# A change to a kernel

A Trainium2 kernel in raw Bass. Each change is traced through the code before it is run; then its result is given, and at the end why.

## The inputs

The reference program's inputs, by name, type and shape:

~~~text
x: float32 [8, 112, 512]
ctx_2048: float32 [8, 375, 512]
mask_BxSx4224_bf0: bool [8, 112, 1056]
L0_xattn_wq: float32 [512, 512]
L0_xattn_wk: float32 [512, 512]
L0_xattn_wv: float32 [512, 512]
L0_xattn_wo: float32 [512, 512]
L0_ffn_gate_weight: float32 [8, 512]
L0_ffn_gate_up_proj: float32 [8, 2048, 512]
L0_ffn_down_proj: float32 [8, 512, 1024]
~~~

## The kernel

This version passes the check below. Parts that the changes do not touch are left out, as marked.

~~~python
import concourse.bass as bass
from concourse import mybir
from contextlib import ExitStack
F32 = mybir.dt.float32
F32R = mybir.dt.float32r
BF16 = mybir.dt.bfloat16
I32 = mybir.dt.int32
U32 = mybir.dt.uint32
ACT = mybir.ActivationFunctionType
ALU = mybir.AluOpType
AX = mybir.AxisListType
NB = 8
S = 112
D = 512
KT = D // 128
C = 375
NEW = 0
CTX = S
KEYS = S + C
KP = KEYS + 1
CROWS = [128, 128, C - 256]
NE = 8
I = 1024
IT = I // 128
# ... lines 25 to 32 stand in the diff
EPS = 1e-5
PAIRS = NB // 2
ZW = 1028
UW = 2 * D + D
def build_kernel(nc, x, ctxt, wq, wk, wv, wo, gate_w, units, out):
    slots = nc.dram_tensor("slots", (ROWS, RW), F32, kind="Internal").ap()
    stack = ExitStack()
    with stack:
        def sem(name):
            return stack.enter_context(nc.semaphore(name))
        def pb(name):
            return stack.enter_context(nc.psum_tensor(name, [128, 512], F32))
        top = [(nc.sbuf_base + 63) // 64 * 64]
        def at(name, shape, dt, offset):
            return nc.alloc_sbuf_tensor_at(name, shape, dt, offset=offset)
        def size(shape, dt):
# ... lines 49 to 52 left out
        def sb(name, shape, dt):
            offset = top[0]
            top[0] += size(shape, dt)
            return at(name, shape, dt, offset)
        ident = sb("ident", [128, 128], F32)
        zero = sb("zero", [128, ZW], F32)
# ... lines 59 to 61 left out
        ebase = sb("ebase", [S, NE], F32)
        padid = sb("padid", [128, 2], F32)
        half = sb("half", [128, 8], F32)
        minus = sb("minus", [S, 1], F32)
        iotai = sb("iotai", [128, 24], I32)
        w_all = sb("w_all", [S, NB, 2], F32)
        row_all = sb("row_all", [S, NB, 2], I32)
# ... lines 69 to 72 left out
        aspare = sb("aspare", [1, 1], F32)
# ... lines 74 to 76 left out
        mr_all = sb("mr_all", [S, NB, 2], F32)
        ve_all = sb("ve_all", [S, NB], F32)
        mr = sb("mr", [S, 2, 2], F32)
        st2 = sb("st2", [S, 2, 6], F32)
        mv2 = sb("mv2", [S, 2, 2], F32)
        ve2 = sb("ve2", [S, 2, 1], F32)
        rs2 = sb("rs2", [S, 2, 1], F32)
        mx = sb("mx", [S, 2, 1], F32)
        nm = sb("nm", [S, 2, 1], F32)
        esum = sb("esum", [S, 2, 1], F32)
        rinv = sb("rinv", [S, 2, 1], F32)
        lgs = sb("lgs", [S, 2, 8], F32)
        mx8 = sb("mx8", [S, 2, 8], F32)
        ix8 = sb("ix8", [S, 2, 8], U32)
        ixf = sb("ixf", [S, 2, 2], F32)
        mask = sb("mask", [S, 2, 2, 8], F32)
# ... lines 93 to 102 stand in the diff
        dl = sb("dl", [S, 2, 1], F32)
        el = sb("el", [S, 2, 1], F32)
        el1 = sb("el1", [S, 2, 1], F32)
        wts = sb("wts", [S, 2, 2], F32)
        idx = [[sb(f"idx{a}{s}", [S, 1], I32) for s in range(2)] for a in range(2)]
        gwT = sb("gwT", [128, KT, NE], F32)
        o_xn2 = top[0]
        xn2_all = sb("xn2_all", [S, NB, D], F32)
        xr = [sb(f"xr{a}", [S, 2, RW], F32) for a in range(2)]
        o_w = top[0]
        wTh = [None] * 4
        wTl = [None] * 4
        for n in range(4):
            wTh[n] = sb(f"wTh{n}", [128, KT, D], F32R)
            wTl[n] = sb(f"wTl{n}", [128, KT, D], F32R)
        wnat = [at(f"wnat{n}", [128, KT, D], F32, o_xn2 + n * KT * D * 4) for n in range(2)]
        o_x = top[0]
        x_all = sb("x_all", [S, NB, D], F32)
# ... lines 121 to 151 left out
        GU = 8
# ... lines 153 to 155 left out
        hs = [at(f"hs{n}", [128, CAP], F32, o_s + 8256 + n * 1024) for n in range(2)]
        hf = [at(f"hf{n}", [128, CAP], F32, o_s + 10304 + n * 1024) for n in range(2)]
# ... lines 158 to 161 left out
        eh = [at(f"eh{n}", [128, KT, CAP], F32R, o_x + n * 8192) for n in range(2)]
        el_ = [at(f"el_{n}", [128, KT, CAP], F32R, o_x + n * 8192 + 4096) for n in range(2)]
        ys = at("ys", [128, 2, D], F32, o_e)
        hh = [at(f"hh{n}", [128, CAP], F32R, o_e + 4096 + n * 1024) for n in range(2)]
        hl = [at(f"hl{n}", [128, CAP], F32R, o_e + 6144 + n * 1024) for n in range(2)]
        T = [pb(f"T{n}") for n in range(3)]
        PJ = [pb(f"PJ{n}") for n in range(2)]
        SC = [pb(f"SC{n}") for n in range(2)]
        R = pb("R")
# ... lines 171 to 180 left out
        const_step = sem("const_step")
# ... lines 182 to 184 left out
        x_T, x_hi, x_lo = sem("x_T"), sem("x_hi"), sem("x_lo")
        pj, pj_hi, pj_lo = sem("pj"), sem("pj_hi"), sem("pj_lo")
        c_T, c_hi, c_lo = sem("c_T"), sem("c_hi"), sem("c_lo")
        v_hi, v_lo = sem("v_hi"), sem("v_lo")
        vn_mm, vn_hi, vn_lo = sem("vn_mm"), sem("vn_hi"), sem("vn_lo")
        scores, negmax, expd, sum_inv = sem("scores"), sem("negmax"), sem("expd"), sem("sum_inv")
        a_T, a_hi, a_lo = sem("a_T"), sem("a_hi"), sem("a_lo")
        attn, attn_out = sem("attn"), sem("attn_out")
        o_T, o_hi, o_lo = sem("o_T"), sem("o_hi"), sem("o_lo")
        wo_mm, x2_ok = sem("wo_mm"), sem("x2_ok")
        x2_stat, x2_rstd, x2_norm, x2_copy = sem("x2_stat"), sem("x2_rstd"), sem("x2_norm"), sem("x2_copy")
        x2_T, x2_Tok = sem("x2_T"), sem("x2_Tok")
        logits, masked, prefix, rows_ok = sem("logits"), sem("masked"), sem("prefix"), sem("rows_ok")
        gap_ready, gap_exp = sem("gap_ready"), sem("gap_exp")
        total, most_ok = sem("total"), sem("most_ok")
        vchain = sem("vchain")
# ... lines 201 to 208 stand in the diff
            for k in range(n):
                if within is not None and k == n // 2:
                    within()
                first = start and k == 0
                end = stop and k == n - 1
                nc.tensor.matmul(o, lh(k), rh(k), start=first, stop=False)
                nc.tensor.matmul(o, lh(k), rl(k), start=False, stop=False)
                last = nc.tensor.matmul(o, ll(k), rh(k), start=False, stop=end)
            return last
        def transposes(bank, blocks, rows=None):
            last = None
            for col, src, p, f in blocks:
                last = nc.tensor.transpose(bank[0:f, col:col + p], src, ident[0:p, 0:p])
            return last
        W0 = [T[0], T[1], T[2], SC[0]]
        def pe_w_rows(n, k, bank, rs):
# ... lines 225 to 252 left out
        def pe_scores(pe, a):
            hl_matmul(SC[a][0:S, 0:KP], lambda k: qTh[:, k, a * S:a * S + S], lambda k: qTl[:, k, a * S:a * S + S],
# ... lines 255 to 278 left out
        def pe_wo(pe, g, a, bank, within=None):
# ... lines 280 to 286 left out
        def pe_logits(pe, g, a, bank=R):
# ... lines 288 to 291 left out
            last.then_inc(logits, 1)
        def pe_prefix(pe, g, a):
            pe.wait_ge(masked, g + 1)
            o = R[0:S, 16 + 8 * a:24 + 8 * a]
            nc.tensor.matmul(o, tri[:, :], mboth[:, a, :], start=True, stop=False)
            nc.tensor.matmul(o, ones[:, :], msum[:, 1 - a, :], start=False, stop=True).then_inc(prefix, 1)
        u_in = [sem(f"u_in{n}") for n in range(NG)]
        xe_in = [sem(f"xe_in{n}") for n in range(2)]
        u_hi, u_lo = sem("u_hi"), sem("u_lo")
        e_T, e_hi, e_lo = sem("e_T"), sem("e_hi"), sem("e_lo")
        gu_mm, silu_ok, h_ok = sem("gu_mm"), sem("silu_ok"), sem("h_ok")
        y_mm, y_ok, yidx_ok = sem("y_mm"), sem("y_ok"), sem("yidx_ok")
        y_added, y_free = sem("y_added"), sem("y_free")
        o_zero, o_scat = sem("o_zero"), sem("o_scat")
        UB = 2 * IT
        LG = GU - 2
        def pe_eT(e, t, bank):
            transposes(bank, [(128 * k, xe[e][:, t, 128 * k:128 * k + 128], 128, 128)
                              for k in range(KT)]).then_inc(e_T, 1)
        def pe_gu(pe, it, u):
            e = u // IT
            pe.wait_ge(u_lo, it * UB + u + 1)
            if u % IT == 0:
                pe.wait_ge(e_lo, 2 * (2 * it + e) + 2)
            wh, wl = uh[u % GU], ul[u % GU]
            for w in range(2):
                last = hl_matmul(PJ[u % 2][:, w * CAP:(w + 1) * CAP],
                                 lambda k: wh[:, w * D + 128 * k:w * D + 128 * k + 128],
                                 lambda k: wl[:, w * D + 128 * k:w * D + 128 * k + 128],
                                 lambda k: eh[e][:, k, :], lambda k: el_[e][:, k, :], KT)
            last.then_inc(gu_mm, 1)
        def pe_down(pe, it, u):
            i = u % IT
            pe.wait_ge(h_ok, it * UB + u + 1)
            if u == IT:
                pe.wait_ge(y_ok, 4 * it + 2)
            b = u % 2
            wh, wl = uh[u % GU][:, 2 * D:UW], ul[u % GU][:, 2 * D:UW]
            for t in range(2):
                o = SC[t][:, :]
                s = slice(128 * t, 128 * t + 128)
                nc.tensor.matmul(o, hh[b][:, s], wh, start=i == 0, stop=False)
                nc.tensor.matmul(o, hh[b][:, s], wl, start=False, stop=False)
                last = nc.tensor.matmul(o, hl[b][:, s], wh, start=False, stop=i == IT - 1)
# ... lines 336 to 344 stand in the diff
                    if t == 0:
# ... lines 346 to 354 stand in the diff
            pe.wait_ge(wq_half, 16)
            for k in range(KT):
                pe_w_rows(0, k, W0[k], (0, 1))
            pe.wait_ge(w_in[0], 16)
            for k in range(KT):
                pe_w_rows(0, k, W0[k], (2, 3)).then_inc(w_T, 1)
            pe_xT(pe, 0, 0, SC[1])
            pe_xT(pe, 1, 1, R)
            pe.wait_ge(w_lo, 4)
            pe.wait_ge(x_lo, 2)
            pe_proj(pe, 0, 0, PJ[0])
            for k in range(KT):
                pe_w(pe, 1, k, W0[k])
            pe_proj(pe, 0, 1, PJ[1])
            pe.wait_ge(w_lo, 5)
            pe_w(pe, 2, 0, W0[0])
# ... lines 371 to 383 left out
            pe_cT(pe, 0, 0, 0, T[0])
            pe_w(pe, 3, 0, SC[1])
            pe.wait_ge(w_lo, 10)
            pe_cT(pe, 0, 0, 1, T[1])
            pe.wait_ge(w_lo, 11)
            pe_cT(pe, 0, 0, 2, T[2])
            pe.wait_ge(c_lo, 1)
            pe_cT(pe, 0, 0, 3, T[0])
# ... lines 392 to 397 left out
            pe_w(pe, 3, 2, SC[1])
            pe.wait_ge(ctx_in[1], 32)
            pe.wait_ge(c_lo, 2)
            pe_cT(pe, 1, 1, 0, T[1])
            pe.wait_ge(c_lo, 3)
            pe_cT(pe, 1, 1, 1, T[2])
# ... lines 404 to 408 left out
            pe_cT(pe, 1, 1, 2, T[0])
            pe.wait_ge(w_lo, 16)
            pe.wait_ge(c_lo, 5)
            pe_cT(pe, 1, 1, 3, T[1])
            def body(p, more):
# ... lines 414 to 416 left out
                pe_aT(pe, A, 0, T[0])
                pe.wait_ge(c_lo, 4 * B + 4)
                pe_scores(pe, 1)
                pe_attn(pe, A, 0, PJ[0], 2, lambda: pe_aT(pe, B, 1, T[1]))
                if more:
                    pe_xT(pe, NA, 0, T[2])
                    pe_xT(pe, NA + 1, 1, T[0])
                pe_attn(pe, B, 1, PJ[1], 0, lambda: pe_oT(pe, A, SC[0]))
                pe_wo(pe, A, 0, PJ[0], lambda: pe_oT(pe, B, SC[1]))
# ... lines 426 to 430 left out
                pe_x2T(pe, A, 0, T[1])
# ... lines 432 to 435 left out
                pe_x2T(pe, B, 1, T[2])
# ... lines 437 to 441 left out
                if more:
                    pe.wait_ge(ctx_in[0], 32 * p + 64)
                    pe_cT(pe, NA, 0, 0, T[0])
                    pe_cT(pe, NA, 0, 1, T[1])
                    pe.wait_ge(pj_lo, 4 * p + 6)
                    pe_proj(pe, p + 1, 3, PJ[1])
                    pe_cT(pe, NA, 0, 2, T[2])
                    pe.wait_ge(c_lo, 4 * NA + 1)
                    pe_cT(pe, NA, 0, 3, T[0])
                pe_prefix(pe, B, 1)
                if more:
# ... lines 453 to 455 left out
                    pe.wait_ge(c_lo, 4 * NA + 2)
                    pe_cT(pe, NA + 1, 1, 0, T[1])
                    pe.wait_ge(c_lo, 4 * NA + 3)
                    pe_cT(pe, NA + 1, 1, 1, T[2])
                    pe.wait_ge(pj_lo, 4 * p + 8)
                    pe.wait_ge(c_lo, 4 * NA + 4)
                    pe_scores(pe, 0)
                    pe_cT(pe, NA + 1, 1, 2, T[0])
                    pe.wait_ge(c_lo, 4 * NA + 5)
                    pe_cT(pe, NA + 1, 1, 3, T[1])
            with pe.Fori(0, PAIRS - 1) as p:
                body(p, True)
            body(PAIRS - 1, False)
            pe.wait_ge(rows_ok, NB)
            nc.tensor.matmul(PJ[0][0:S, 0:8], ones[:, :], msum[:, 1, :], start=True, stop=True).then_inc(total, 1)
            pe.wait_ge(xe_in[0], 16)
# ... lines 472 to 477 stand in the diff
            longest = pe.value_load(mosti[0:1, 0:1], min_val=0, max_val=TOK)
            with pe.If(longest > CAP):
                pe.wait_ge(y_ok, 2 * NE)
# ... lines 481 to 486 stand in the diff
        @block.scalar
        def _(act):
            def copy(o, i, s, n=1):
                nc.scalar.activation(o, i, ACT.Copy).then_inc(s, n)
            def hi_w(n, k, bank):
                act.wait_ge(w_T, 4 * n + k + 1)
                copy(wTh[n][:, k, :], bank[:, :], w_hi)
            def hi_x(g, a, bank):
                act.wait_ge(x_T, g + 1)
                copy(xTh[:, :, a * S:a * S + S], bank[:, 0:KT * S].rearrange("p (k t) -> p k t", k=KT), x_hi)
            def hi_pj(n, c, bank):
                act.wait_ge(pj, n)
                v = bank[:, 0:4 * S].rearrange("p (m t) -> p m t", m=2)
                m = 2 * (c % 2)
                if c < 2:
                    copy(qTh[:, m:m + 2, :], v, pj_hi)
                else:
                    copy(kTh[:, m:m + 2, :, 0:S], v.rearrange("p m (a t) -> p m a t", a=2), pj_hi)
            def hi_c(g, a, k):
                act.wait_ge(c_T, 4 * g + k + 1)
                copy(kTh[:, k, a, CTX:KEYS], T[(k + a) % 3][:, 0:C], c_hi)
# ... lines 508 to 514 left out
            def do_exp(g, a):
                act.wait_ge(negmax, g + 1)
                nc.scalar.activation(ex[a][:, 0:KEYS], SC[a][0:S, 0:KEYS], ACT.Exp, bias=nm[:, a, :],
# ... lines 518 to 521 left out
            def do_o(g, a, bank):
                act.wait_ge(attn, g + 1)
                act.wait_ge(sum_inv, g + 1)
                nc.scalar.activation(on[:, :], bank[0:S, :], ACT.Copy, scale=rinv[:, a, :]).then_inc(attn_out, 1)
# ... lines 526 to 540 left out
            hi_x(0, 0, SC[1])
# ... lines 542 to 553 left out
            hi_w(3, 0, SC[1])
# ... lines 555 to 559 left out
            hi_w(3, 2, SC[1])
# ... lines 561 to 566 left out
            def body(p, more):
# ... lines 568 to 570 left out
                hi_a(A, 0, T[0])
                do_exp(B, 1)
                hi_a(B, 1, T[1])
                do_o(A, 0, PJ[0])
                if more:
                    hi_x(NA, 0, T[2])
                    hi_x(NA + 1, 1, T[0])
                hi_o(A, 0, SC[0])
                do_o(B, 1, PJ[1])
                hi_o(B, 1, SC[1])
# ... lines 581 to 583 left out
                x2T_out(A, T[1])
# ... lines 585 to 588 left out
                x2T_out(B, T[2])
# ... lines 590 to 598 left out
                gap(B, 1)
                if more:
                    hi_v(0, p + 2)
                    hi_vn(NA, 0, PJ[0])
                    hi_c(NA + 1, 1, 0)
                    hi_c(NA + 1, 1, 1)
                    hi_v(1, p + 2)
                    hi_c(NA + 1, 1, 2)
                    hi_c(NA + 1, 1, 3)
            def hi_u(it, u):
                act.wait_ge(u_in[u % NG], 16 * (it * (UB // NG) + u // NG + 1))
                copy(uh[u % GU][:, :], ng[u % NG][:, :], u_hi)
            def hi_e(n, e, t, bank):
                act.wait_ge(e_T, n)
                copy(eh[e][:, :, 128 * t:128 * t + 128], bank[:, :].rearrange("p (k s) -> p k s", k=KT), e_hi)
            def y_out(it, e):
                act.wait_ge(y_free, 2 * it + e + 1)
                for t in range(2):
# ... lines 617 to 635 stand in the diff
            for u in range(NG):
                hi_u(0, u)
            hi_e(1, 0, 0, R)
# ... lines 639 to 644 stand in the diff
            act.wait_ge(most_ok, 1)
            longest = act.value_load(mosti[0:1, 0:1], min_val=0, max_val=TOK)
            with act.If(longest > CAP):
                for u in range(LG):
# ... lines 649 to 654 stand in the diff
        @block.vector
        def _(dve):
            v = nc.vector
            def lo(o, psum, hi, s):
                v.tensor_tensor(o, psum, hi.bitcast(F32), ALU.subtract).then_inc(s, 1)
            chain = [0, 0]
            def link(ins, plain=False):
                ins.then_inc(vchain, 1)
                chain[1] += 1
                dve.wait_ge(vchain, chain[0] + chain[1])
                if plain:
                    met()
            def met():
                v.memset(spare[0:1, 0:1], 0.0)
            def lo_w(n, k, bank):
                dve.wait_ge(w_hi, 4 * n + k + 1)
                lo(wTl[n][:, k, :], bank[:, :], wTh[n][:, k, :], w_lo)
            def stat_x(g, n, part):
                for b in range(g, g + n):
                    link(v.bn_stats(st[:, b % 2, :], x_all[:, b, :]), plain=True)
                    link(v.bn_aggr(mr_all[:, b, :], st[:, b % 2, :]))
                if part:
                    v.tensor_scalar(ve_all[:, part[0]:part[1]], mr_all[:, part[0]:part[1], 1], EPS, None, ALU.add)\
                        .then_inc(x_stat, 1)
            def norm_x(g, powers):
                dve.wait_ge(x_rstd, powers)
                link(v.tensor_copy(mr[:, :, :], mr_all[:, bass.ds(g, 2), :]))
                for a in range(2):
                    v.tensor_scalar(xn[a][:, :], x_all[:, g + a, :], mr[:, a, 0:1], mr[:, a, 1:2],
                                    ALU.subtract, ALU.mult).then_inc(x_norm, 1)
# ... lines 685 to 697 left out
            def lo_c(g, a, k):
                dve.wait_ge(c_hi, 4 * g + k + 1)
                lo(kTl[:, k, a, CTX:KEYS], T[(k + a) % 3][:, 0:C], kTh[:, k, a, CTX:KEYS], c_lo)
# ... lines 701 to 703 left out
            def do_max(g, a):
                dve.wait_ge(scores, g + 1)
                link(v.reduce_max(mx[:, a, :], SC[a][0:S, 0:KEYS], AX.X))
                v.tensor_scalar(nm[:, a, :], mx[:, a, :], -SCALE, None, ALU.mult).then_inc(negmax, 1)
# ... lines 708 to 716 left out
            def x2_stats(g, a, bank):
                dve.wait_ge(wo_mm, g + 1)
                v.tensor_tensor(x_all[:, g, :], bank[0:S, :], x_all[:, g, :], ALU.add).then_inc(x2_ok, 1)
                dve.wait_ge(x2_ok, g + 1)
                met()
                link(v.bn_stats(st2[:, a, :], x_all[:, g, :]), plain=True)
                link(v.bn_aggr(mv2[:, a, :], st2[:, a, :]))
                v.tensor_scalar(ve2[:, a, :], mv2[:, a, 1:2], EPS, None, ALU.add).then_inc(x2_stat, 1)
            def x2_norms(g, a, used):
                dve.wait_ge(x2_rstd, g + 1)
                dve.wait_ge(row_free[a], used)
                v.tensor_scalar(xr[a][:, 0, 0:D], x_all[:, g, :], mv2[:, a, 0:1], rs2[:, a, :],
                                ALU.subtract, ALU.mult).then_inc(x2_norm, 1)
            def topk(g, a, bank=R):
                dve.wait_ge(logits, g + 1)
                if a and bank is R:
                    dve.wait_ge(prefix, g)
                    v.tensor_copy(pos[:, 0, :], R[0:S, 16:24])
                link(v.tensor_copy(lgs[:, a, :], bank[0:S, 8 * a:8 * a + 8]), plain=True)
                link(v.max(mx8[:, a, :], lgs[:, a, :]), plain=True)
                link(v.max_index(ix8[:, a, :], mx8[:, a, :], lgs[:, a, :]))
                link(v.tensor_copy(ixf[:, a, :], ix8[:, a, 0:2]))
                v.tensor_scalar(mask[:, a, 0, :], iota8[:, :], ixf[:, a, 0:1], None, ALU.is_equal)
                link(v.tensor_scalar(mask[:, a, 1, :], iota8[:, :], ixf[:, a, 1:2], None, ALU.is_equal))
                v.tensor_tensor(mboth[:, a, :], mask[:, a, 0, :], mask[:, a, 1, :], ALU.add).then_inc(masked, 1)
                v.tensor_tensor(dl[:, a, :], mx8[:, a, 1:2], mx8[:, a, 0:1], ALU.subtract).then_inc(gap_ready, 1)
                dve.wait_ge(masked, g + 1)
                link(v.tensor_tensor(msum[:, a, :], msum[:, 1 - a, :], mboth[:, a, :], ALU.add))
            def rows(g, a):
# ... lines 746 to 757 stand in the diff
                v.tensor_copy(idx[a][0][:, :], rowf[:, a, 0:1])
                v.tensor_copy(idx[a][1][:, :], rowf[:, a, 1:2])
                v.tensor_copy(row_all[:, g, :], rowf[:, a, :]).then_inc(rows_ok, 1)
            dve.wait_ge(const_ready, 3)
            dve.wait_ge(x_in[0], 16)
            stat_x(0, 2, (0, 2))
            norm_x(0, 1)
            for k in range(KT):
                lo_w(0, k, W0[k])
            lo_x(0, 0, SC[1])
            lo_x(1, 1, R)
            lo_pj(1, 0, PJ[0])
            for k in range(KT):
                lo_w(1, k, W0[k])
            lo_pj(2, 1, PJ[1])
            lo_w(2, 0, W0[0])
# ... lines 774 to 783 left out
            lo_w(3, 0, SC[1])
# ... lines 785 to 789 left out
            lo_w(3, 2, SC[1])
# ... lines 791 to 796 left out
            stat_x(6, 2, (2, NB))
            def body(p, more):
# ... lines 799 to 801 left out
                lo_a(A, 0, T[0])
# ... lines 803 to 805 left out
                lo_a(B, 1, T[1])
                inv(B, 1)
                if more:
                    lo_x(NA, 0, T[2])
                    lo_x(NA + 1, 1, T[0])
                lo_o(A, 0, SC[0])
                lo_o(B, 1, SC[1])
# ... lines 813 to 836 left out
                else:
                    topk(A, 0)
                    dve.wait_ge(prefix, NB - 1)
                    link(v.tensor_copy(pos[:, 0, :], R[0:S, 16:24]))
# ... lines 841 to 843 left out
            def lo_u(it, u):
                dve.wait_ge(u_hi, it * UB + u + 1)
# ... lines 846 to 850 left out
            def experts(it, more=True):
                for u in range(UB):
                    e, i = u // IT, u % IT
                    b = u % 2
                    if i == 4:
                        link(v.scalar_tensor_tensor(yidt[:, e, :], xe[e][:, :, D + 1], 0.0, padid[:, :],
                                                    ALU.is_equal, ALU.mult))
                        v.scalar_tensor_tensor(yidx[:, e, :], xe[e][:, :, D + 1], -1.0, yidt[:, e, :],
                                               ALU.add, ALU.add).then_inc(yidx_ok, 1)
                    dve.wait_ge(silu_ok, it * UB + u + 1)
                    link(v.tensor_tensor(hf[b][:, :], PJ[b][:, CAP:2 * CAP], hs[b][:, :], ALU.mult))
                    link(v.tensor_copy(hh[b][:, :], hf[b][:, :]))
                    v.tensor_tensor(hl[b][:, :], hf[b][:, :], hh[b][:, :].bitcast(F32), ALU.subtract)\
                        .then_inc(h_ok, 1)
                    if more or u + LG < UB:
                        lo_u(it, u + LG)
                    if (i == 3 or i == 6) and (more or e == 0):
                        lo_e(2 * (2 * it + e + 1) + 1 + i // 6, (e + 1) % 2, i // 6, R)
            def looped(first, last, f):
                before = chain[0] + chain[1]
                per = LINKS[f.__name__]
                with dve.Fori(first, last) as p:
                    chain[0], chain[1] = before + (p - first) * per, 0
# ... lines 874 to 885 stand in the diff
            lo_e(2, 0, 1, SC[0])
            for u in range(NG, LG):
                lo_u(0, u)
            dve.wait_ge(most_ok, 1)
            looped(0, NE // 2 - 1, experts)
            experts(NE // 2 - 1, False)
            longest = dve.value_load(mosti[0:1, 0:1], min_val=0, max_val=TOK)
            with dve.If(longest > CAP):
                for u in range(LG):
                    lo_u(NE // 2, u)
                lo_e(2 * NE + 1, 0, 0, R)
                lo_e(2 * NE + 2, 0, 1, SC[0])
                looped(NE // 2, ROUNDS * NE // 2 - 1, experts)
                experts(ROUNDS * NE // 2 - 1, False)
        @block.gpsimd
        def _(pool):
            g_ = nc.gpsimd
            g_.memset(ident[:, :], 0.0).then_inc(const_step, 1)
            pool.wait_ge(const_step, 1)
            g_.affine_select(out=ident[:, :], in_=ident[:, :], compare_op=ALU.not_equal, fill=1.0, base=0,
                             pattern=[[-1, 128]], channel_multiplier=1).then_inc(const_ready, 1)
            g_.memset(half[:, :], -0.5).then_inc(const_step, 1)
            g_.memset(minus[:, :], -1.0).then_inc(const_step, 1)
            g_.memset(zero[:, :], 0.0).then_inc(const_step, 1)
            for a in range(2):
                g_.memset(kTh[:, :, a, KEYS:KP].bitcast(F32), 0.0).then_inc(const_step, 1)
                g_.memset(kTl[:, :, a, KEYS:KP].bitcast(F32), 0.0).then_inc(const_step, 1)
                g_.memset(ex[a][:, KEYS:512], 0.0).then_inc(const_step, 1)
            g_.memset(ones[:, :], 1.0).then_inc(const_step, 1)
# ... lines 915 to 921 stand in the diff
            pool.wait_ge(const_step, 17)
            g_.affine_select(out=tri[:, :], in_=tri[:, :], compare_op=ALU.is_gt, fill=0.0, base=0,
                             pattern=[[1, S]], channel_multiplier=-1).then_inc(const_step, 1)
            g_.tensor_copy(iota8[:, :], iotai[0:S, 0:8]).then_inc(const_step, 1)
            g_.tensor_copy(ebase[:, :], iotai[0:S, 8:16]).then_inc(const_step, 1)
            g_.tensor_copy(padid[:, :], iotai[:, 16:18]).then_inc(const_step, 1)
            g_.tensor_copy(xr[0][:, :, D + 1], iotai[0:S, 18:20]).then_inc(const_step, 1)
            g_.tensor_scalar(xr[1][:, :, D + 1], iotai[0:S, 18:20], float(S), None, ALU.add).then_inc(const_step, 1)
            pool.wait_ge(const_step, 23)
            flag = [0]
            def signal(s, n=1):
                g_.memset(flags[0:1, flag[0]:flag[0] + 1], 0.0).then_inc(s, n)
                flag[0] += 1
            signal(row_free[0])
            signal(row_free[1])
            signal(y_free)
            signal(const_ready, 2)
            def power(o, i, ready, n, done):
                pool.wait_ge(ready, n)
                g_.tensor_tensor(o, i, half[0:S, 0:1], ALU.pow).then_inc(done, 1)
            def lo_v(g, a):
                pool.wait_ge(c_T, 4 * g + 4)
                for j, n in enumerate(CROWS):
                    pool.wait_ge(v_hi, 3 * g + j + 1)
                    g_.tensor_tensor(vl[a][0:n, j, :], cn[a][0:n, j, :], vh[a][0:n, j, :].bitcast(F32),
                                     ALU.subtract).then_inc(v_lo, 1)
            def weights(g, a):
                pool.wait_ge(gap_exp, g + 1)
                g_.tensor_scalar(el1[:, a, :], el[:, a, :], 1.0, None, ALU.add).then_inc(wchain, 1)
                pool.wait_ge(wchain, 6 * g + 1)
                g_.tensor_tensor(wts[:, a, 0:1], el1[:, a, :], minus[:, :], ALU.pow).then_inc(wchain, 1)
                pool.wait_ge(wchain, 6 * g + 2)
                g_.tensor_tensor(wts[:, a, 1:2], el[:, a, :], wts[:, a, 0:1], ALU.mult).then_inc(wchain, 1)
                g_.tensor_scalar(xr[a][:, :, D + 1], xr[a][:, :, D + 1], 2.0 * S, None, ALU.add).then_inc(wchain, 1)
                pool.wait_ge(wchain, 6 * g + 4)
                g_.tensor_copy(w_all[:, g, :], wts[:, a, :]).then_inc(wchain, 1)
                g_.tensor_copy(xr[a][:, :, D], wts[:, a, :]).then_inc(wchain, 1)
            def scatter(g, a):
                pool.wait_ge(wchain, 6 * g + 6)
                pool.wait_ge(rows_ok, g + 1)
                pool.wait_ge(x2_copy, 2 * g + 2)
                for s in range(2):
                    pool.indirect_dma_start(slots[:, :], bass.IndirectOffsetOnAxis(idx[a][s][:, :], 0),
                                            xr[a][:, s, :], None).then_inc(scattered[a], 16)
            def powers(a, b, n):
                pool.wait_ge(x_stat, n)
                g_.tensor_tensor(mr_all[:, a:b, 1], ve_all[:, a:b], half[0:S, 0:b - a], ALU.pow).then_inc(x_rstd, 1)
# ... lines 969 to 971 left out
            powers(2, NB, 2)
            pool.wait_ge(zeroed, 16 * ZN)
            def body(p, more):
# ... lines 975 to 992 left out
            for p in range(PAIRS):
                body(p, p < PAIRS - 1)
            def add_y(n, e):
                pool.wait_ge(yidx_ok, n + 1)
                for t in range(2):
                    pool.wait_ge(y_ok, 2 * n + 1 + t)
                    pool.indirect_dma_start(out[:, :], bass.IndirectOffsetOnAxis(yidx[:, e, t:t + 1], 0),
                                            ys[:, t, :], None, compute_op=ALU.add).then_inc(y_added, 16)
                pool.wait_ge(y_added, 32 * n + 32)
                signal(y_free)
            pool.wait_ge(x2_out, 16 * NB + 16 * 2)
# ... lines 1004 to 1007 left out
            with pool.If(longest > CAP):
                pool.wait_ge(o_zero, 16 * ZF)
                for a in range(2):
                    g_.tensor_scalar(xr[0][:, a, D + 1:D + 2], xr[0][:, a, D + 1:D + 2], -float(TOK), None, ALU.add)\
                        .then_inc(pchain, 1)
                for g in range(NB):
# ... lines 1014 to 1016 left out
                    for s in range(2):
                        g_.tensor_copy(xr[0][:, s, 0:D], xn2_all[:, g, :]).then_inc(pchain, 1)
                        g_.tensor_copy(idx[0][s][:, :], row_all[:, g, s:s + 1]).then_inc(pchain, 1)
                        g_.tensor_scalar(xr[0][:, s, D + 1:D + 2], xr[0][:, s, D + 1:D + 2], float(2 * S if g == 0 else S),
                                         None, ALU.add).then_inc(pchain, 1)
                    g_.tensor_copy(xr[0][:, :, D], w_all[:, g, :]).then_inc(pchain, 1)
                    pool.wait_ge(pchain, 9 + 7 * g)
                    for s in range(2):
                        pool.indirect_dma_start(slots[:, :], bass.IndirectOffsetOnAxis(idx[0][s][:, :], 0),
                                                xr[0][:, s, :], None).then_inc(o_scat, 16)
                for n in range(NE, ROUNDS * NE):
                    add_y(n, n % 2)
        @block.sync
        def _(sp):
# ... lines 1031 to 1034 left out
            def load_ctx(g, a):
                sp.dma_start(cn[a][:, 0:2, :], ctxt[g, 0:256, :].rearrange("(j p) d -> p j d", p=128))\
                    .then_inc(ctx_in[a], 16)
                sp.dma_start(cn[a][0:CROWS[2], 2, :], ctxt[g, 256:C, :]).then_inc(ctx_in[a], 16)
            wqv = wq.rearrange("(r p) d -> p r d", p=128)
            sp.dma_start(x_all[:, 0:2, :], xv[:, 0:2, :]).then_inc(x_in[0], 16)
            sp.dma_start(wnat[0][:, 0:2, :], wqv[:, 0:2, :]).then_inc(wq_half, 16)
            sp.dma_start(wnat[0][:, 2:KT, :], wqv[:, 2:KT, :]).then_inc(w_in[0], 16)
            load_w(1)
            sp.dma_start(gwn[:, :], gate_w).then_inc(gw_in, 16)
            load_ctx(0, 0)
            sp.wait_ge(w_T, 4)
            load_w(2)
            sp.dma_start(x_all[:, 2:NB, :], xv[:, 2:NB, :]).then_inc(x_in[1], 16)
            load_ctx(1, 1)
            sp.wait_ge(w_T, 8)
# ... lines 1051 to 1057 stand in the diff
                sp.dma_start(out[bass.ds(g * S, S), :], x_all[:, g, :]).then_inc(x2_out, 16)
            with sp.Fori(0, PAIRS - 1) as p:
                sp.wait_ge(attn, 2 * p + 1)
                load_ctx(2 * p + 2, 0)
                sp.wait_ge(attn, 2 * p + 2)
                load_ctx(2 * p + 3, 1)
                store_x2(2 * p)
                store_x2(2 * p + 1)
            def load_u(e, i, n):
                sp.dma_start(ng[n][:, :], units[e, i, :, :]).then_inc(u_in[n], 16)
            sp.wait_ge(pj, 4 * PAIRS)
            for n in range(NG):
                load_u(0, n, n)
            store_x2(NB - 2)
# ... lines 1072 to 1080 stand in the diff
                    sp.wait_ge(u_lo, it * UB + u + 1)
                    load_u((u + NG) // IT, (u + NG) % IT, u % NG)
            sp.wait_ge(x2_out, 16 * NB + 16 * 2)
# ... lines 1084 to 1115 stand in the diff
                load_ahead(NE // 2, range(LG))
# ... lines 1117 to 1130 stand in the diff
def kernel(**inputs):
    import numpy as _np
    import concourse.bacc as _bacc
    from concourse import mybir as _mybir
    from concourse.bass_utils import run_bass_kernel_spmd as _run
    gu = _np.asarray(inputs["L0_ffn_gate_up_proj"]).reshape(NE, 2, IT, 128, KT, 128)
    dn = _np.asarray(inputs["L0_ffn_down_proj"]).reshape(NE, D, IT, 128)
    laid = dict(inputs)
    laid["units"] = _np.concatenate([gu.transpose(0, 2, 5, 1, 4, 3).reshape(NE, IT, 128, 2 * D),
                                     dn.transpose(0, 2, 3, 1)], axis=3)
    nc = _bacc.Bacc("TRN2", target_bir_lowering=False, num_devices=1)
    arrays, args = {}, []
    for name in _INS:
        a = _np.ascontiguousarray(laid[name])
        arrays[f"in_{name}"] = a
        args.append(nc.dram_tensor(f"in_{name}", a.shape, _mybir.dt.from_np(a.dtype), kind="ExternalInput").ap())
# ... lines 1147 to 1149 left out
    return r.results[0]["out"][0:TOK].reshape(NB, S, D)
~~~

## The check

Each version is built for the chip and then run in the instruction-level simulator with its race detector on. The run must end, and the outputs must be finite and agree with the reference within bounds. A version can fail by a data race, a semaphore race, a deadlock, NaN or inf, wrong values, a read of memory that it has not written, or a refusal by the build. The simulator fills memory that was never written with NaN and refuses most reads of bytes that still belong to an earlier tile.

## Change 1, to the kernel above

~~~diff
--- before.py
+++ after.py
@@ -25,8 +25,8 @@
 CAP = 256
 ROUNDS = 4
 RW = D + 2
-RROWS = NE * CAP
-ROWS = ROUNDS * RROWS
+ER = ROUNDS * CAP
+ROWS = NE * ER
 TOK = NB * S
 OUTR = TOK + CAP
 SCALE = float(D) ** -0.5
@@ -93,10 +93,6 @@
         mboth = sb("mboth", [S, 2, 8], BF16)
         msum = sb("msum", [S, 2, 8], BF16)
         pos = sb("pos", [S, 2, 8], F32)
-        rr = sb("rr", [S, 2, 8], F32)
-        rr2 = sb("rr2", [S, 2, 8], F32)
-        rr3 = sb("rr3", [S, 2, 8], F32)
-        rb = sb("rb", [S, 2, 8], F32)
         row8 = sb("row8", [S, 2, 8], F32)
         junk = sb("junk", [S, 2, 2, 8], F32)
         rowf = sb("rowf", [S, 2, 2], F32)
@@ -201,8 +197,8 @@
         wchain = sem("wchain")
         pchain = sem("pchain")
         ZR = 2
-        ZN = RROWS // (128 * ZR)
-        ZF = (ROWS - RROWS) // (128 * ZR)
+        ZN = NE
+        ZF = NE * (ROUNDS - 1)
         block = stack.enter_context(nc.Block())
         def hl_matmul(o, lh, ll, rh, rl, n, start=True, stop=True, within=None):
             last = None
@@ -336,9 +332,12 @@
                 if i == IT - 1:
                     last.then_inc(y_mm, 1)
         def pe_experts(pe, it, more=True):
-            for u in range(UB):
+            for u in range(1, UB + 1):
                 e, i = u // IT, u % IT
-                pe_gu(pe, it, u)
+                if u < UB:
+                    pe_gu(pe, it, u)
+                elif more:
+                    pe_gu(pe, it + 1, 0)
                 if (i == 3 or i == 6) and (more or e == 0):
                     t = i // 6
                     nxt = 2 * it + e + 1
@@ -346,9 +345,7 @@
                         pe.wait_ge(xe_in[(e + 1) % 2], 16 * (it + e + 1))
                     pe.wait_ge(e_lo, 2 * nxt + t)
                     pe_eT((e + 1) % 2, t, R)
-                if u:
-                    pe_down(pe, it, u - 1)
-            pe_down(pe, it, UB - 1)
+                pe_down(pe, it, u - 1)
         @block.tensor
         def _(pe):
             pe.wait_ge(const_ready, 1)
@@ -472,6 +469,7 @@
             pe_eT(0, 0, R)
             pe_eT(0, 1, SC[0])
             pe.wait_ge(most_ok, 1)
+            pe_gu(pe, 0, 0)
             with pe.Fori(0, NE // 2 - 1) as j:
                 pe_experts(pe, j)
             pe_experts(pe, NE // 2 - 1, more=False)
@@ -481,6 +479,7 @@
                 pe.wait_ge(xe_in[0], 16 * (NE // 2 + 1))
                 pe_eT(0, 0, R)
                 pe_eT(0, 1, SC[0])
+                pe_gu(pe, NE // 2, 0)
                 with pe.Fori(NE // 2, ROUNDS * NE // 2 - 1) as j:
                     pe_experts(pe, j)
                 pe_experts(pe, ROUNDS * NE // 2 - 1, more=False)
@@ -617,19 +616,23 @@
                     act.wait_ge(y_mm, 2 * (2 * it + e) + 1 + t)
                     nc.scalar.activation(ys[:, t, :], SC[t][:, :], ACT.Copy,
                                          scale=xe[e][:, t, D:D + 1]).then_inc(y_ok, 1)
+            def silu(it, u):
+                act.wait_ge(gu_mm, it * UB + u + 1)
+                nc.scalar.activation(hs[u % 2][:, :], PJ[u % 2][:, 0:CAP], ACT.Silu).then_inc(silu_ok, 1)
             def experts(it, more=True):
-                nc.scalar.activation(aspare[0:1, 0:1], half[0:1, 0:1], ACT.Silu)
-                for u in range(UB):
+                for u in range(1, UB + 1):
                     e, i = u // IT, u % IT
-                    act.wait_ge(gu_mm, it * UB + u + 1)
-                    nc.scalar.activation(hs[u % 2][:, :], PJ[u % 2][:, 0:CAP], ACT.Silu).then_inc(silu_ok, 1)
-                    if more or u + LG < UB:
-                        hi_u(it, u + LG)
+                    if u < UB:
+                        silu(it, u)
+                        if more or u + LG < UB:
+                            hi_u(it, u + LG)
+                    elif more:
+                        silu(it + 1, 0)
+                        hi_u(it + 1, LG)
                     if (i == 3 or i == 6) and (more or e == 0):
                         hi_e(2 * (2 * it + e + 1) + 1 + i // 6, (e + 1) % 2, i // 6, R)
-                    if i == 0 and e == 1:
-                        y_out(it, 0)
-                y_out(it, 1)
+                    if i == 0:
+                        y_out(it, e - 1)
             with act.Fori(0, PAIRS - 1) as p:
                 body(p, True)
             body(PAIRS - 1, False)
@@ -639,6 +642,9 @@
             hi_e(2, 0, 1, SC[0])
             for u in range(NG, LG):
                 hi_u(0, u)
+            nc.scalar.activation(aspare[0:1, 0:1], half[0:1, 0:1], ACT.Silu)
+            silu(0, 0)
+            hi_u(0, LG)
             with act.Fori(0, NE // 2 - 1) as j:
                 experts(j)
             experts(NE // 2 - 1, more=False)
@@ -649,6 +655,8 @@
                     hi_u(NE // 2, u)
                 hi_e(2 * NE + 1, 0, 0, R)
                 hi_e(2 * NE + 2, 0, 1, SC[0])
+                silu(NE // 2, 0)
+                hi_u(NE // 2, LG)
                 with act.Fori(NE // 2, ROUNDS * NE // 2 - 1) as j:
                     experts(j)
                 experts(ROUNDS * NE // 2 - 1, more=False)
@@ -746,12 +754,7 @@
                 if a:
                     dve.wait_ge(prefix, g + 1)
                     link(v.tensor_copy(pos[:, 1, :], R[0:S, 24:32]))
-                v.tensor_tensor(rb[:, a, :], pos[:, a, :], ebase[:, :], ALU.add)
-                link(v.tensor_scalar(rr[:, a, :], pos[:, a, :], float(CAP), None, ALU.is_ge))
-                link(v.scalar_tensor_tensor(rr2[:, a, :], pos[:, a, :], 2.0 * CAP, rr[:, a, :], ALU.is_ge, ALU.add))
-                link(v.scalar_tensor_tensor(rr3[:, a, :], pos[:, a, :], 3.0 * CAP, rr2[:, a, :], ALU.is_ge, ALU.add))
-                link(v.scalar_tensor_tensor(row8[:, a, :], rr3[:, a, :], float(RROWS - CAP), rb[:, a, :],
-                                            ALU.mult, ALU.add))
+                link(v.tensor_tensor(row8[:, a, :], pos[:, a, :], ebase[:, :], ALU.add))
                 v.tensor_tensor(junk[:, a, 0, :], row8[:, a, :], mask[:, a, 0, :], ALU.mult)
                 link(v.tensor_tensor(junk[:, a, 1, :], row8[:, a, :], mask[:, a, 1, :], ALU.mult))
                 link(v.reduce_sum(rowf[:, a, :], junk[:, a, :, :], AX.X))
@@ -874,12 +877,13 @@
                     f(p, True)
                     assert chain[1] == per, (f.__name__, chain[1])
                 chain[0], chain[1] = before + (last - first) * per, 0
-            LINKS = {"body": 32, "experts": 34}
+            LINKS = {"body": 26, "experts": 34}
             looped(0, PAIRS - 1, body)
             body(PAIRS - 1, False)
             dve.wait_ge(total, 1)
             link(v.reduce_max(most[:, 0:1], PJ[0][0:S, 0:8], AX.X))
             v.tensor_copy(mosti[:, 0:1], most[:, 0:1]).then_inc(most_ok, 1)
+            dve.wait_ge(wchain, 6 * NB)
             for u in range(NG):
                 lo_u(0, u)
             lo_e(1, 0, 0, R)
@@ -915,7 +919,7 @@
             g_.memset(tri[:, :], 1.0).then_inc(const_step, 1)
             g_.memset(msum[:, 1, :], 0.0).then_inc(const_step, 1)
             g_.iota(iotai[0:S, 0:8], pattern=[[1, 8]], base=0, channel_multiplier=0).then_inc(const_step, 1)
-            g_.iota(iotai[0:S, 8:16], pattern=[[CAP, 8]], base=0, channel_multiplier=0).then_inc(const_step, 1)
+            g_.iota(iotai[0:S, 8:16], pattern=[[ER, 8]], base=0, channel_multiplier=0).then_inc(const_step, 1)
             g_.iota(iotai[:, 16:18], pattern=[[128, 2]], base=TOK + 1, channel_multiplier=1).then_inc(const_step, 1)
             g_.iota(iotai[0:S, 18:20], pattern=[[0, 2]], base=1 - 2 * S, channel_multiplier=1)\
                 .then_inc(const_step, 1)
@@ -1051,7 +1055,7 @@
             load_w(3)
             sp.wait_ge(const_step, 4)
             for n in range(ZN):
-                sp.dma_start(slots[256 * n:256 * n + 256, :].rearrange("(p r) w -> p (r w)", p=128),
+                sp.dma_start(slots[ER * n:ER * n + CAP, :].rearrange("(p r) w -> p (r w)", p=128),
                              zero[:, :]).then_inc(zeroed, 16)
             def store_x2(g):
                 sp.wait_ge(x2_ok, g + 1)
@@ -1072,9 +1076,9 @@
             store_x2(NB - 1)
             for n in range(2):
                 sp.dma_start(out[TOK + 128 * n:TOK + 128 * n + 128, :], zero[:, 0:D]).then_inc(x2_out, 16)
-            def load_xe(n, par):
+            def load_xe(row, par):
                 sp.dma_start(xe[par][:, :, :],
-                             slots[bass.ds(n * CAP, CAP), :].rearrange("(t p) w -> p t w", p=128))\
+                             slots[bass.ds(row, CAP), :].rearrange("(t p) w -> p t w", p=128))\
                     .then_inc(xe_in[par], 16)
             def load_ahead(it, us):
                 for u in us:
@@ -1084,32 +1088,36 @@
             for a in range(2):
                 sp.wait_ge(scattered[a], 32 * PAIRS)
             load_xe(0, 0)
-            load_xe(1, 1)
+            load_xe(ER, 1)
             load_ahead(0, range(LG))
-            def experts(it, e0, e2, more=True):
+            def experts(it, e0, e2, row2=0, more=True):
+                ys_done, ids_done = sp.snap(4 * it + 4), sp.snap(2 * it + 2)
+                row2 = row2 if isinstance(row2, int) else sp.snap(row2)
+                row3 = row2 + ER if isinstance(row2, int) else sp.snap(row2 + ER)
                 for u in range(UB):
                     if u == IT + 1 and more:
                         sp.wait_ge(y_ok, 4 * it + 2)
                         sp.wait_ge(yidx_ok, 2 * it + 1)
-                        load_xe(2 * it + 2, 0)
+                        load_xe(row2, 0)
                     uu = u + LG + NG
                     if more or uu < UB:
                         sp.wait_ge(u_lo, it * UB + u + LG + 1)
                         load_u(e0 + uu // IT if uu < UB else e2 + uu // IT - 2, uu % IT, uu % NG)
                 if more:
-                    sp.wait_ge(y_ok, 4 * it + 4)
-                    sp.wait_ge(yidx_ok, 2 * it + 2)
-                    load_xe(2 * it + 3, 1)
+                    sp.wait_ge(y_ok, ys_done)
+                    sp.wait_ge(yidx_ok, ids_done)
+                    load_xe(row3, 1)
             with sp.Fori(0, NE // 2 - 1) as j:
-                experts(j, 2 * j, 2 * j + 2)
+                experts(j, 2 * j, 2 * j + 2, 2 * ER * j + 2 * ER)
             experts(NE // 2 - 1, NE - 2, 0, more=False)
             sp.wait_ge(most_ok, 1)
             longest = sp.value_load(mosti[0:1, 0:1], min_val=0, max_val=TOK)
             with sp.If(longest > CAP):
-                for n in range(ZF):
-                    r = RROWS + 128 * ZR * n
-                    sp.dma_start(slots[r:r + 128 * ZR, :].rearrange("(p r) w -> p (r w)", p=128), zero[:, :])\
-                        .then_inc(o_zero, 16)
+                for n in range(NE):
+                    for r in range(1, ROUNDS):
+                        at_row = ER * n + CAP * r
+                        sp.dma_start(slots[at_row:at_row + CAP, :].rearrange("(p r) w -> p (r w)", p=128), zero[:, :])\
+                            .then_inc(o_zero, 16)
                 sp.wait_ge(u_lo, NE * IT)
                 for n in range(NG):
                     load_u(0, n, n)
@@ -1117,14 +1125,14 @@
                 sp.wait_ge(o_scat, 32 * NB)
                 sp.wait_ge(y_ok, 2 * NE)
                 sp.wait_ge(yidx_ok, NE)
-                load_xe(NE, 0)
-                load_xe(NE + 1, 1)
+                load_xe(CAP, 0)
+                load_xe(ER + CAP, 1)
                 def first_bodies(r):
                     with sp.Fori(0, NE // 2 - 1) as j:
-                        experts(r * (NE // 2) + j, 2 * j, 2 * j + 2)
+                        experts(r * (NE // 2) + j, 2 * j, 2 * j + 2, 2 * ER * j + 2 * ER + r * CAP)
                 with sp.Fori(1, ROUNDS - 1) as r:
                     first_bodies(r)
-                    experts(r * (NE // 2) + NE // 2 - 1, NE - 2, 0)
+                    experts(r * (NE // 2) + NE // 2 - 1, NE - 2, 0, r * CAP + CAP)
                 first_bodies(ROUNDS - 1)
                 experts(ROUNDS * (NE // 2) - 1, NE - 2, 0, more=False)
 _INS = ["x", "ctx_2048", "L0_xattn_wq", "L0_xattn_wk", "L0_xattn_wv", "L0_xattn_wo", "L0_ffn_gate_weight", "units"]
~~~

### Trace

1. Hunks in order.
- Constants: `ER = ROUNDS * CAP` = 1024 and `ROWS = NE * ER` = 8192. The `slots` layout changes.
- Tiles `rr`, `rr2`, `rr3` and `rb` are removed.
- `ZN = NE`, `ZF = NE * (ROUNDS - 1)`.
- `pe_experts` is rotated to u = 1..16, with a `pe_gu` prologue. It touches PJ, SC, R, u_lo, e_lo and h_ok.
- ACT `experts` is rotated the same way. It touches hs, uh, ys, silu_ok, u_hi and y_ok.
- `rows` computes row8 = pos + ebase. LINKS body goes from 32 to 26.
- DVE gains a wait on wchain 6*NB.
- The iota step becomes ER.
- SP changes the zeroing rows and the `load_xe` row argument, and adds snapped values.

2. Do the new slot rows fit? `row8 = pos + ebase` gives e*1024 + pos, with pos at most 895. The largest is 7168 + 895 = 8063, below 8192. The old ROWS was 4*8*256 = 8192 as well. Initial zeroing covers rows 1024n..1024n+255 for n = 0..7, so zeroed reaches 16*8 = 16*ZN. One block is 256*514 elements = 128*1028, which matches ZW. The overflow branch zeroes 8*3 blocks at 1024n + 256r, r = 1..3, and ZF = 24. Every row that a later round loads is written.

3. Do the loads pick the right rows? In round 0 with j = 0, row2 = 2048 (expert 2) and row3 = 3072. With j = 2, row2 = 6144 and row3 = 7168, experts 6 and 7. The overflow prologue loads 256 and 1280. The last body of round r = 1 loads 512, which is expert 0 of round 2. All agree with the layout.

4. The link count. The old `rows` had four links (rr, rr2, rr3, row8) where one stands now, so three fewer per call and six per body: 32 - 6 = 26. `pos[:, 0, :]` copied in `topk` is followed by linked instructions before `rows` reads it, and the printed final-pair path links it directly. The call site of `rows` in the body is not printed.

5. The wchain wait. `weights` increments wchain six times per group: el1, two wts, the column D+1, w_all, column D. Eight groups give 48 = 6*NB. Only Pool increments it, and its work for the last group needs gap_exp and earlier DVE results, none of which lies behind the new wait. No cycle forms.

6. PJ and hs reuse in the rotated loop. PE order is now gu(0,0); then gu(1), down(0), gu(2), down(1), and so on to gu(15), down(14), gu(it+1,0), down(it,15). gu(it+1,0) writes PJ[0], last read for u = 14. down(it,14) came just before and waited `h_ok >= it*16+15`, so both the Silu and the DVE multiply of u = 14 have finished. hs[0] written by `silu(it + 1, 0)` is covered by the same chain. In the prologue, PJ[0] held the total, and PE waits most_ok first.

7. Are the inputs of gu(it+1,0) present? It waits e_lo >= 4*it+6. DVE gives that at e = 1, i = 6, u = 14. It also waits u_lo >= 16*it+17, given by `lo_u(it, 11 + 6)` at u = 11. Neither needs the early gu, so no deadlock appears.

8. Weight slots. `hi_u(it + 1, LG)` writes slot 6, last held by unit 14. It follows silu(it+1,0), so gu(it+1,0) has completed, and down(it,14) stands ahead of it in PE's program order. The Trainium skill's TensorE page says matmuls start and complete in program order. The u_hi sequence is 6 in the prologue, 7..21 in body 0, then 22: contiguous, as DVE expects.

9. The accumulator banks SC[0] and SC[1]. Writers are `pe_down` with `start=i == 0`; the reader is `y_out`, `activation(ys[:, t, :], SC[t][:, :], ...)`. The reuse guard in `pe_down` is only:
`if u == IT: pe.wait_ge(y_ok, 4 * it + 2)`.
For it = 0, u = 8, PE waits y_ok 2. ACT supplies it in u = 8, where i = 0 calls `y_out(it, 0)`. That change inside a body is ordered.

10. What orders the change across bodies, y_out(0,1) against down(1,0)? PE in body 1 does gu(1,1), then down(1,0), whose u is 0, so the y_ok wait is absent. Its only wait is `h_ok >= 1*16+0+1` = 17. DVE's seventeenth h_ok follows `silu_ok >= 17`. In the old code ACT reached that Silu only after `y_out(it, 1)` at the end of body 0, so h_ok 17 carried the fact that SC was read. In the new code ACT at u = 16 runs `silu(it + 1, 0)`, then `hi_u(it + 1, LG)`, and only then `y_out(it, e - 1)` = y_out(0,1). silu_ok 17 therefore fires before either SC read.

11. Could another wait carry that order?
- gu(1,1) waits u_lo >= 18, given by DVE at u = 12 of body 0.
- DVE between h_ok 16 and 17 does `lo_u(0, 21)`, needing u_hi 22, which ACT raised at u = 15. It also waits silu_ok 17. It has no y_ok wait, and the yidx work is at i == 4.
- PE's xe_in and e_lo waits for R come at i = 3, after down(1,0).
- `pe.Fori` is a loop on one engine's stream, and no printed line joins engines there.
Nothing remains that orders y_out(0,1) before down(1,0).

12. How the overlap occurs. After silu(1,0), ACT copies a 1536-column unit, then waits `y_free >= 2`, which needs the accumulate DMAs of expert 0. Only then does it read SC[0] and SC[1]. Meanwhile PE needs down(0,15), gu(1,1) and h_ok 17 before it writes SC[0] with start=True. A PE write and an ACT read of the same bank and quadrants have no ordering edge. The Trainium skill's PSUM page states that such an overlap raises an error and returns wrong data. It recurs at every boundary with more=True.

13. Remaining places. The Silu table warm-up moves ahead of silu(0,0), and `aspare` has no printed reader. ys reuse is still guarded by y_free. `sp.snap(4 * it + 4)` also receives a plain integer in the bodies outside loops; whether snap takes one is not shown, and it is a lesser risk for a build refusal.

14. Weighing. Layout, counts and unit pipeline hold. The SC banks lost the order that came from ACT's program order, and the first body boundary meets it on the ordinary path, whatever the timing. Overwritten partial sums could also give wrong values, but the race detector should speak first. The forecast is a data race on SC between `pe_down(it+1, 0)` and `y_out(it, 1)`.

Verdict before the run: it fails with a data race (chance of passing: 6 in 100).

### Result

The version failed with a data race.

~~~text
PsumBankConflict: PSUM bank conflict (core 0): PE WRITE(SC0) and the earlier Activation READ(SC0) both use PSUM bank 5, partitions 0-31, and nothing orders them: the earlier instruction is Activation instruction #218 and engine PE is only synchronized with Activation instructions through #216.
Prior Instruction I-3683 : ACT Activation wait:S[y_mm]>=R[Activation_tmp_3550] out=[dt.float32@ys_175_set:[[1024, 128], [1, 512]]] in=[dt.float32@SC0_set:[[512, 128], [1, 512]], 0, dt.float32@xe1_150_set+512:[[1028, 128], [1, 1]], 0] func=ActivationFunctionType.Copy  update:S[y_ok]++1
Current Instruction I-1008 :  PE Matmult wait:S[h_ok]>=R[PE_tmp_1005] out=[dt.float32@SC0_set:[[512, 128], [1, 512]]] in=[dt.float32r@uh0_155_set+1024:[[1536, 128], [1, 512]], dt.float32r@hh0_176_set:[[256, 128], [1, 128]]] start_tensor_calc=True stop_tensor_calc=False tile_size=(128, 128) tile_position=(0, 0) 
~~~

## Trying a fix

Steps 9 to 12 found this fault. PE instruction I-1008, waiting only on `h_ok`, writes SC0 for `pe_down(it + 1, 0)`, unordered after Activation #218, the `y_out(it, 1)` read; PE is synchronized only through #216. A repair needs a `y_ok` wait at every expert's first accumulation, including `u == 0`.

~~~diff
--- before.py
+++ after.py
@@ -320,6 +320,6 @@
             i = u % IT
             pe.wait_ge(h_ok, it * UB + u + 1)
-            if u == IT:
-                pe.wait_ge(y_ok, 4 * it + 2)
+            if i == 0:
+                pe.wait_ge(y_ok, 4 * it + 2 * (u // IT))
             b = u % 2
             wh, wl = uh[u % GU][:, 2 * D:UW], ul[u % GU][:, 2 * D:UW]
~~~

At `u == 0` PE now waits for `y_ok` to reach `4 * it`, so both SC reads of the previous body have finished; the first body waits for 0 and the overflow entry for 16, already reached. `y_out(it, 1)` needs `down(it, 15)`, a unit load and the adds of the preceding expert, none behind the new wait, so no cycle forms. A second hidden race on the overflow path or in the changed rows remains the main risk. Chance of passing: 87 in 100.

The patched version passed the check.

The run confirms the cure in the simulator; the patched version was not run on a chip. The wait supplies the missing order at the body boundary and keeps the rotated loops and the new slot rows. It gives up overlap between `pe_down(it + 1, 0)` and `y_out(it, 1)`. A `y_ok` wait is not the only possible repair, as the text before the patch has it: calling `y_out(it, 1)` before `silu(it + 1, 0)` on ACT is another place to mend, untried here. The result does not show whether the overflow branch was exercised.

## Why change 1 failed

The Trainium skill's PSUM page gives the rule: two engines on one PSUM bank and quadrant need an order. Before the change, ACT's program order put `y_out(it, 1)` ahead of the next body's first Silu, so `h_ok` carried that order to PE.

The fault could show on a chip, depending on timing: for accesses that overlap, that page reports collision error 1004 and wrong reads, and a write completed before the read would replace the sum.

The trace in hindsight. Steps 9 to 12 decided it.

Step 7, "given by `lo_u(it, 11 + 6)` at u = 11", is false: u_lo = it*16+17 comes from unit 16, `lo_u(it, 10 + 6)`, at u = 10.

Step 11, "u_lo >= 18, given by DVE at u = 12", is false: unit 17 is split at u = 11.

Step 8, "The u_hi sequence is 6 in the prologue, 7..21 in body 0, then 22", gives unit indices. The u_hi values are 7, then 8..22, then 23.

None of these affects the finding.

Step 13's doubt about `snap` on integers is settled: the failing version reached the simulator with those calls, and the patched version keeps them and passed. Step 4 rested partly on the left-out call site of `rows`.

To carry over. When a loop is rotated so that the next body's first stage is issued before this body's evacuation of an accumulator bank, check that the next body's first write to that bank still has a wait that implies that evacuation.
